# Two-layer masked grouped-query cross-attention with residual layer normalisation over 32 batches

A Trainium2 kernel in raw Bass, and a series of changes to it. Each change is traced through the code, then its result is given.

The kernel runs two attention layers over 32 batches as a software pipeline: each slot `(L, i)` does the softmax and value products of layer `L` for batch `main`, the row maxima of the other layer `O` for `ahead`, the output projection and normalisation of `O` for `post`, and the query and key projections of `L` for `proj`. Queries, keys and maxima are split into three BF16 parts, which the sync engine's DMAs stack into `qs` and `ks` so that six part products and the subtracted maximum come out of one matmul. Every slot walks twelve pieces on the tensor, scalar and vector engines, while GPSIMD computes remainders, residual sums and the reciprocal square root. One PSUM bank, `job`, serves in turn for projections, transposes and maxima, and `take_job_bank` waits for the previous evacuation. All order between engines comes from counted semaphores; the first and last slots are unrolled with guards from `exists`, and the middle ones run in `Fori`.

## The inputs

The reference program's inputs, by name, type and shape:

~~~text
x: float32 [32, 112, 512]
ctx_2048: float32 [32, 375, 512]
mask_Bx1xSxS2_ff0: float32 [32, 1, 112, 375]
L0_xattn_Wq: float32 [512, 512]
L0_xattn_bq: float32 [512]
L0_xattn_Wk: float32 [512, 128]
L0_xattn_bk: float32 [128]
L0_xattn_Wv: float32 [512, 128]
L0_xattn_bv: float32 [128]
L0_xattn_Wo: float32 [512, 512]
L0_xattn_bo: float32 [512]
L0_xattn_gamma: float32 [512]
L0_xattn_beta: float32 [512]
L1_xattn_Wq: float32 [512, 512]
L1_xattn_bq: float32 [512]
L1_xattn_Wk: float32 [512, 128]
L1_xattn_bk: float32 [128]
L1_xattn_Wv: float32 [512, 128]
L1_xattn_bv: float32 [128]
L1_xattn_Wo: float32 [512, 512]
L1_xattn_bo: float32 [512]
L1_xattn_gamma: float32 [512]
L1_xattn_beta: float32 [512]
~~~

## The kernel

This version passes the check below.

~~~python
import concourse.bass as bass
from concourse import mybir
from contextlib import ExitStack
F32 = mybir.dt.float32
BF16 = mybir.dt.bfloat16
U32 = mybir.dt.uint32
I32 = mybir.dt.int32
ALU = mybir.AluOpType
ACT = mybir.ActivationFunctionType
AX_X = mybir.AxisListType.X
B, S, S2, D = 32, 112, 375, 512
NH, NKV, HD = 32, 8, 16
NG = NH // NKV
LAYERS = 2
P = 128
DC = D // P
KC = 3
KCS = S2 // KC
GL = NG * S
SCALE = float(HD) ** -0.5
EPS = 1e-6
LOWEST = -3.0e38
TERMS = [(0, 0), (0, 1), (1, 0), (1, 1), (0, 2), (2, 0)]
NT = len(TERMS)
KT = NT * HD
PARTS = 3
KM = KT + PARTS
MLOADS = 2
MROW = B * S * S2 // (MLOADS * KCS)
PIECES = 12
HALF = PIECES // 2
NPV = PIECES // 2
RING = 6
HEADS_AT = [0, 0, 0, 3, 3, 3, 3, 4, 4, 4, 4, 4]
HEAD0 = [sum(HEADS_AT[:k]) for k in range(PIECES + 1)]
HH = NH // 2
NSTACK = 2 * NT
assert KCS * KC == S2 and HEAD0[-1] == NH and KM <= P and HEAD0[8] == HH
def units(L, i):
    main = i if L == 0 else i - 1
    ahead = i - 1 if L == 0 else i + 1
    post = ahead - 1
    proj = main + 1
    return main, ahead, post, proj
def exists(L, i):
    if i is None:
        return True, True, True, True
    return tuple(0 <= b < B for b in units(L, i))
def need(eng, sem, value):
    if isinstance(value, int) and value <= 0:
        return
    eng.wait_ge(sem, value)
def piece(k):
    half, chunk, pair = k // HALF, (k % HALF) // 2, k % 2
    return chunk, [4 * half + 2 * pair + j for j in range(2)]
def cross_attention_two_layers(nc, xT_d, x_d, ctxT_d, mask_d, mflat_d, W, out):
    with ExitStack() as ctx:
        def sb(name, shape, dt=F32):
            return ctx.enter_context(nc.sbuf_tensor(name, shape, dt))
        def ps(name, shape, dt=F32):
            return ctx.enter_context(nc.psum_tensor(name, shape, dt))
        def sem(name):
            return ctx.enter_context(nc.semaphore(name))
        def per_layer(make, name, *a):
            return [make(f"{name}{L}", *a) for L in range(LAYERS)]
        wq = per_layer(sb, "wq", [P, DC, NG, P])
        wk = per_layer(sb, "wk", [P, DC, P])
        wv = per_layer(sb, "wv", [P, DC, P])
        wo = per_layer(sb, "wo", [P, NG, D])
        bq = per_layer(sb, "bq", [P, NG])
        bqs = per_layer(sb, "bqs", [P, NG])
        bk = per_layer(sb, "bk", [P, 1])
        bv = per_layer(sb, "bv", [KCS, P])
        bo = per_layer(sb, "bo", [S, D])
        gamma = per_layer(sb, "gamma", [S, D])
        beta = per_layer(sb, "beta", [S, D])
        ident = sb("ident", [P, P])
        ident4 = sb("ident4", [S, NG, S])
        negident = sb("negident", [S, S], BF16)
        neghalf = sb("neghalf", [S, 1])
        zero = sb("zero", [S, 1])
        pause = sb("pause", [S, 1])
        mcols = sb("mcols", [KCS, MLOADS])
        mcol = sb("mcol", [KCS, 1])
        mrow = sb("mrow", [1, 2])
        mflag = sb("mflag", [1, 1], I32)
        ctxT = per_layer(sb, "ctxT", [P, DC, S2])
        xT = per_layer(sb, "xT", [P, DC, S])
        xin = sb("xin", [S, D])
        mask = per_layer(sb, "mask", [S, S2])
        qf = sb("qf", [P, GL])
        qr = sb("qr", [P, GL])
        qp = sb("qp", [P, PARTS, GL], BF16)
        kf = sb("kf", [P, S2])
        kr = sb("kr", [P, S2])
        kp = per_layer(sb, "kp", [P, PARTS, S2], BF16)
        qs = per_layer(sb, "qs", [P, NKV, GL], BF16)
        ks = per_layer(sb, "ks", [P, NKV, S2], BF16)
        vs = per_layer(sb, "vs", [KCS, KC, NKV, HD, 2])
        scratch = sb("scratch", [S, S2])
        mx = per_layer(sb, "mx", [S, NH])
        mr = sb("mr", [S, HH])
        mp = sb("mp", [S, PARTS, HH], BF16)
        mT = sb("mT", [PARTS * HH, S], BF16)
        probs = sb("probs", [KCS, RING, 2, GL])
        mbits = probs[:, :, :, :].rearrange("p a b c -> p (a b c)").bitcast(U32)[:, 0:MROW]
        oraw = [sb(f"oraw{h}", [P, GL]) for h in range(2)]
        oc = sb("oc", [P, GL])
        osum = sb("osum", [P, GL])
        orec = sb("orec", [P, GL])
        on = sb("on", [P, GL])
        res = per_layer(sb, "res", [S, D])
        tsum = sb("tsum", [S, D])
        stats = sb("stats", [S, 6])
        mv = sb("mv", [S, 2])
        veps = sb("veps", [S, 1])
        rstd = sb("rstd", [S, 1])
        zg = sb("zg", [S, D])
        y = per_layer(sb, "y", [S, D])
        sc = [ps(f"sc{h}", [P, 2, 512]) for h in range(2)]
        ms = [ps(f"ms{h}", [P, 512]) for h in range(2)]
        pv = ps("pv", [P, 512])
        job = ps("job", [P, 512])
        w_in = sem("w_in")
        mf_in = sem("mf_in")
        consts = sem("consts")
        ids = sem("ids")
        idd = sem("idd")
        flag_col = sem("flag_col")
        flag_row = sem("flag_row")
        flag_ok = sem("flag_ok")
        ctx_in = per_layer(sem, "ctx_in")
        mask_in = per_layer(sem, "mask_in")
        xT_in = sem("xT_in")
        x_in = sem("x_in")
        k_ps = per_layer(sem, "k_ps")
        v_ps = per_layer(sem, "v_ps")
        q_ps = per_layer(sem, "q_ps")
        o_ps = per_layer(sem, "o_ps")
        t_ps = sem("t_ps")
        mt_ps = per_layer(sem, "mt_ps")
        k_evac = per_layer(sem, "k_evac")
        q_evac = per_layer(sem, "q_evac")
        k_p1 = per_layer(sem, "k_p1")
        k_r = per_layer(sem, "k_r")
        k_p2 = per_layer(sem, "k_p2")
        k_p3 = per_layer(sem, "k_p3")
        q_p1 = per_layer(sem, "q_p1")
        q_r = per_layer(sem, "q_r")
        q_p2 = per_layer(sem, "q_p2")
        q_p3 = per_layer(sem, "q_p3")
        v_ready = per_layer(sem, "v_ready")
        xT_ready = sem("xT_ready")
        stack = [[sem(f"stack{L}{h}") for h in range(2)] for L in range(LAYERS)]
        m_rows = [[sem(f"m_rows{L}{h}") for h in range(2)] for L in range(LAYERS)]
        ms_ps = per_layer(sem, "ms_ps")
        m_masked = per_layer(sem, "m_masked")
        max_done = per_layer(sem, "max_done")
        m_part = per_layer(sem, "m_part")
        mt_evac = per_layer(sem, "mt_evac")
        sc_ps = per_layer(sem, "sc_ps")
        exp_done = per_layer(sem, "exp_done")
        pv_ps = per_layer(sem, "pv_ps")
        pv_evac = [[sem(f"pv_evac{L}{h}") for h in range(2)] for L in range(LAYERS)]
        o_in = per_layer(sem, "o_in")
        o_rec = per_layer(sem, "o_rec")
        on_ready = per_layer(sem, "on_ready")
        res_ready = per_layer(sem, "res_ready")
        o_evac = per_layer(sem, "o_evac")
        ln = per_layer(sem, "ln")
        rs_ready = per_layer(sem, "rs_ready")
        zg_ready = per_layer(sem, "zg_ready")
        y_ready = per_layer(sem, "y_ready")
        out_done = sem("out_done")
        NW = 10 * LAYERS
        block = ctx.enter_context(nc.Block())
        @block.sync
        def _(sp):
            def load_ctx(L, b):
                sp.dma_start(ctxT[L][:, :, :].rearrange("p a b -> p (a b)"), ctxT_d[b]).then_inc(ctx_in[L], 16)
            def load_mask(L, b):
                sp.dma_start(mask[L][:, :], mask_d[b]).then_inc(mask_in[L], 16)
            def load_xT(b):
                sp.dma_start(xT[0][:, :, :].rearrange("p a b -> p (a b)"), xT_d[b]).then_inc(xT_in, 16)
            def load_x(b):
                sp.dma_start(xin[:, :], x_d[b]).then_inc(x_in, 16)
            def stack_terms(L, h, dst, src, which, of=range(PARTS)):
                for t, parts in enumerate(TERMS):
                    if parts[which] not in of:
                        continue
                    sp.dma_start(dst[HD * t:HD * t + HD, 4 * h:4 * h + 4, :].rearrange("d g n -> d (g n)"),
                                 src[64 * h:64 * h + 64, parts[which], :]).then_inc(stack[L][h], 16)
            def max_rows(L, h, count):
                need(sp, mt_evac[L], count)
                sp.dma_start(qs[L][KT:KM, 4 * h:4 * h + 4, :].rearrange("p g n -> p (g n)"), mT[:, :])\
                  .then_inc(m_rows[L][h], 16)
            def outputs(L, h, count):
                need(sp, pv_evac[L][h], count)
                for dst, r0 in ((oc, 0), (osum, 1)):
                    sp.dma_start(dst[64 * h:64 * h + 64, :], oraw[h][r0::2, :]).then_inc(o_in[L], 16)
            def slot(L, i, has):
                main, ahead, post, proj = units(L, i)
                m_ok, a_ok, p_ok, j_ok = has
                O = 1 - L
                def count(value):
                    return value if isinstance(value, int) else sp.snap(value)
                mains, projs, aheads = count(main), count(proj), count(ahead)
                projs1, aheads1 = count(proj + 1), count(ahead + 1)
                main_half2 = count(2 * main + 2)
                ahead_half1 = count(2 * ahead + 1)
                post_scores = count(PIECES * ahead)
                queries_proj, queries_ahead = count(2 * proj + 2), count(2 * ahead + 2)
                if a_ok:
                    need(sp, sc_ps[O], post_scores)
                    load_mask(O, aheads)
                if a_ok:
                    need(sp, q_p3[O], queries_ahead)
                    stack_terms(O, 0, qs[O], qp, 0, of=(2,))
                if p_ok:
                    outputs(O, 1, aheads)
                if a_ok:
                    stack_terms(O, 1, ks[O], kp[O], 1)
                if m_ok:
                    max_rows(L, 1, main_half2)
                if a_ok:
                    stack_terms(O, 1, qs[O], qp, 0)
                if L == 0 and j_ok:
                    need(sp, q_ps[0], projs)
                    load_xT(projs)
                if L == 0 and m_ok:
                    need(sp, res_ready[0], mains)
                    load_x(mains)
                if a_ok and not (isinstance(ahead, int) and ahead + 1 >= B):
                    need(sp, v_ps[O], aheads1)
                    load_ctx(O, aheads1)
                if m_ok:
                    if p_ok:
                        need(sp, on_ready[O], aheads)
                    outputs(L, 0, projs)
                if a_ok:
                    max_rows(O, 0, ahead_half1)
                if p_ok and O == 1:
                    need(sp, y_ready[1], aheads)
                    sp.dma_start(out[post], y[1][:, :]).then_inc(out_done, 16)
                if j_ok:
                    need(sp, k_p3[L], projs1)
                    stack_terms(L, 0, ks[L], kp[L], 1)
                    need(sp, q_p1[L], queries_proj)
                    stack_terms(L, 0, qs[L], qp, 0, of=(0,))
                    need(sp, q_p2[L], queries_proj)
                    stack_terms(L, 0, qs[L], qp, 0, of=(1,))
            def load_rows(L):
                for dst, key in ((bv, "bv"), (bo, "bo"), (gamma, "gamma"), (beta, "beta")):
                    n = dst[L].shape[0]
                    sp.dma_start(dst[L][:, :], W[L][key].to_broadcast([n, dst[L].shape[1]])).then_inc(w_in, 16)
            for L in range(LAYERS):
                sp.dma_start(wk[L][:, :, :].rearrange("p a b -> p (a b)"), W[L]["Wk"]).then_inc(w_in, 16)
                load_ctx(L, 0)
                sp.dma_start(wq[L][:, :, :, :].rearrange("p a b c -> p (a b c)"), W[L]["Wq"]).then_inc(w_in, 16)
                sp.dma_start(wv[L][:, :, :].rearrange("p a b -> p (a b)"), W[L]["Wv"]).then_inc(w_in, 16)
                sp.dma_start(wo[L][:, :, :].rearrange("p a b -> p (a b)"), W[L]["Wo"]).then_inc(w_in, 16)
                sp.dma_start(bq[L][:, :], W[L]["bq"]).then_inc(w_in, 16)
                sp.dma_start(bk[L][:, :], W[L]["bk"]).then_inc(w_in, 16)
                load_rows(L)
            for n in range(MLOADS):
                need(sp, flag_col, n)
                sp.dma_start(mbits, mflat_d[n]).then_inc(mf_in, 16)
            sp.wait_ge(consts, 1)
            run(sp, slot)
            sp.wait_ge(out_done, 16 * B)
        @block.gpsimd
        def _(pool):
            nc.gpsimd.memset(ident[:, :], 0.0).then_inc(ids, 1)
            nc.gpsimd.memset(ident4[:, :, :], 0.0).then_inc(ids, 1)
            nc.gpsimd.memset(negident[:, :], 0.0).then_inc(ids, 1)
            nc.gpsimd.memset(zero[:, :], 0.0).then_inc(ids, 1)
            nc.gpsimd.memset(neghalf[:, :], -0.5).then_inc(ids, 1)
            pool.wait_ge(ids, 5)
            nc.gpsimd.affine_select(out=ident[:, :], in_=ident[:, :], compare_op=ALU.not_equal, fill=1.0,
                                    base=0, pattern=[[-1, P]], channel_multiplier=1).then_inc(idd, 1)
            nc.gpsimd.affine_select(out=ident4[:, :, :], in_=ident4[:, :, :], compare_op=ALU.not_equal, fill=1.0,
                                    base=0, pattern=[[0, NG], [-1, S]], channel_multiplier=1).then_inc(idd, 1)
            nc.gpsimd.affine_select(out=negident[:, :], in_=negident[:, :], compare_op=ALU.not_equal, fill=-1.0,
                                    base=0, pattern=[[-1, S]], channel_multiplier=1).then_inc(idd, 1)
            def slot(L, i, has):
                main, ahead, post, proj = units(L, i)
                m_ok, a_ok, p_ok, j_ok = has
                O = 1 - L
                def max_parts(U, h, b):
                    cols = mx[U][:, HH * h:HH * h + HH]
                    done = 4 * (2 * b + h)
                    need(pool, max_done[U], NH * b + HH * (h + 1))
                    if h == 1:
                        need(pool, mt_ps[U], 2 * b + 1)
                    elif m_ok:
                        need(pool, mt_ps[L], 2 * main + 2)
                    nc.gpsimd.tensor_tensor(mp[:, 0, :], cols, zero[:, :].to_broadcast([S, HH]), ALU.add).then_inc(m_part[U], 1)
                    need(pool, m_part[U], done + 1)
                    nc.gpsimd.tensor_tensor(mr[:, :], cols, mp[:, 0, :], ALU.subtract).then_inc(m_part[U], 1)
                    need(pool, m_part[U], done + 2)
                    nc.gpsimd.tensor_tensor(mp[:, 1, :], mr[:, :], zero[:, :].to_broadcast([S, HH]), ALU.add).then_inc(m_part[U], 1)
                    need(pool, m_part[U], done + 3)
                    nc.gpsimd.tensor_tensor(mp[:, 2, :], mr[:, :], mp[:, 1, :], ALU.subtract)\
                      .then_inc(m_part[U], 1)
                if m_ok:
                    max_parts(L, 1, main)
                if p_ok and O == 0:
                    need(pool, x_in, 16 * (post + 1))
                    need(pool, o_evac[0], post)
                    nc.gpsimd.tensor_tensor(res[0][:, :], xin[:, :], bo[0][:, :], ALU.add).then_inc(res_ready[0], 1)
                if j_ok:
                    need(pool, k_p1[L], proj + 1)
                    nc.gpsimd.tensor_tensor(kr[:, :], kf[:, :], kp[L][:, 0, :], ALU.subtract).then_inc(k_r[L], 1)
                    need(pool, k_p2[L], proj + 1)
                    nc.gpsimd.tensor_tensor(kp[L][:, 2, :], kr[:, :], kp[L][:, 1, :], ALU.subtract).then_inc(k_p3[L], 1)
                if p_ok:
                    need(pool, ln[O], 3 * (post + 1))
                    nc.gpsimd.tensor_tensor(rstd[:, :], veps[:, :], neghalf[:, :], ALU.pow).then_inc(rs_ready[O], 1)
                if a_ok:
                    max_parts(O, 0, ahead)
                if a_ok and O == 1:
                    need(pool, y_ready[0], ahead + 1)
                    need(pool, o_evac[1], ahead)
                    nc.gpsimd.tensor_tensor(res[1][:, :], y[0][:, :], bo[1][:, :], ALU.add).then_inc(res_ready[1], 1)
                if j_ok:
                    for h in range(2):
                        cols = slice(GL // 2 * h, GL // 2 * (h + 1))
                        need(pool, q_p1[L], 2 * proj + h + 1)
                        nc.gpsimd.tensor_tensor(qr[:, cols], qf[:, cols], qp[:, 0, cols], ALU.subtract)\
                          .then_inc(q_r[L], 1)
                    for h in range(2):
                        cols = slice(GL // 2 * h, GL // 2 * (h + 1))
                        need(pool, q_p2[L], 2 * proj + h + 1)
                        nc.gpsimd.tensor_tensor(qp[:, 2, cols], qr[:, cols], qp[:, 1, cols], ALU.subtract)\
                          .then_inc(q_p3[L], 1)
            pool.wait_ge(w_in, 16 * NW)
            run(pool, slot)
        @block.scalar
        def _(act):
            def slot(L, i, has):
                main, ahead, post, proj = units(L, i)
                m_ok, a_ok, p_ok, j_ok = has
                O = 1 - L
                def exp(k):
                    if not m_ok:
                        return
                    need(act, sc_ps[L], PIECES * main + k + 1)
                    if k >= RING:
                        need(act, pv_ps[L], NPV * main + (k - RING) // 2 + 1)
                    elif p_ok:
                        need(act, pv_ps[O], NPV * post + (PIECES - RING + k) // 2 + 1)
                    nc.scalar.activation(probs[:, k % RING, :, :], sc[k % 2][0:KCS, :, 0:GL], ACT.Exp)\
                      .then_inc(exp_done[L], 1)
                def pv_out(U, h, b, before):
                    need(act, pv_ps[U], NPV * b + 3 * (h + 1))
                    if before is not None:
                        need(act, o_in[before[0]], 64 * (before[1] + 1))
                    nc.scalar.copy(oraw[h][:, :], pv[:, 0:GL]).then_inc(pv_evac[U][h], 1)
                def m_out(U, h, b, rows):
                    need(act, mt_ps[U], 2 * b + h + 1)
                    if rows is not None:
                        need(act, m_rows[rows[0]][1 - h], 16 * rows[1])
                    nc.scalar.copy(mT[:, :], job[0:PARTS * HH, 0:S]).then_inc(mt_evac[U], 1)
                for k in range(PIECES):
                    if k == 9 and p_ok and O == 0:
                        need(act, t_ps, post + 1)
                        need(act, q_ps[1], post)
                        nc.scalar.copy(xT[1][:, :, :].rearrange("p a b -> p (a b)"), job[:, 0:GL])\
                          .then_inc(xT_ready, 1)
                    exp(k)
                    if k == 0 and p_ok:
                        first, last = isinstance(main, int) and main < 1, isinstance(main, int) and main > B
                        pv_out(O, 1, post, (O, post - 1) if last else None if first else (L, main - 1))
                    if k == 2 and m_ok:
                        m_out(L, 1, main, (L, main + 1))
                    if k == 4 and j_ok:
                        need(act, k_ps[L], proj + 1)
                        if a_ok:
                            need(act, k_r[O], ahead + 1)
                        if m_ok:
                            need(act, stack[L][0], 16 * NSTACK * (main + 1))
                            need(act, stack[L][1], 16 * NSTACK * (main + 1))
                        nc.scalar.activation(kf[:, :], job[:, 0:S2], ACT.Identity, bias=bk[L][:, 0:1])\
                          .then_inc(k_evac[L], 1)
                        need(act, k_evac[L], proj + 1)
                        nc.scalar.copy(kp[L][:, 0, :], kf[:, :]).then_inc(k_p1[L], 1)
                    if k == 5 and j_ok:
                        need(act, k_r[L], proj + 1)
                        nc.scalar.copy(kp[L][:, 1, :], kr[:, :]).then_inc(k_p2[L], 1)
                    if k == 7 and m_ok:
                        pv_out(L, 0, main, (O, post) if p_ok else None)
                    if k == 8 and a_ok:
                        m_out(O, 0, ahead, (L, main + 1) if m_ok else None)
                    if k == 10 and j_ok:
                        need(act, q_ps[L], proj + 1)
                        if a_ok:
                            need(act, q_r[O], 2 * (ahead + 1))
                            need(act, stack[O][0], 16 * NSTACK * (ahead + 1))
                            need(act, stack[O][1], 16 * NSTACK * (ahead + 1))
                        for c in range(NG):
                            nc.scalar.activation(qf[:, S * c:S * c + S], job[:, S * c:S * c + S], ACT.Identity,
                                                 bias=bqs[L][:, c:c + 1], scale=SCALE).then_inc(q_evac[L], 1)
                        for h in range(2):
                            cols = slice(GL // 2 * h, GL // 2 * (h + 1))
                            need(act, q_evac[L], NG * proj + 2 * h + 2)
                            nc.scalar.copy(qp[:, 0, cols], qf[:, cols]).then_inc(q_p1[L], 1)
                if j_ok:
                    for h in range(2):
                        cols = slice(GL // 2 * h, GL // 2 * (h + 1))
                        need(act, q_r[L], 2 * proj + h + 1)
                        nc.scalar.copy(qp[:, 1, cols], qr[:, cols]).then_inc(q_p2[L], 1)
            act.wait_ge(w_in, 16 * NW)
            act.wait_ge(consts, 1 + LAYERS)
            run(act, slot)
        @block.vector
        def _(dve):
            for L in range(LAYERS):
                nc.vector.memset(qs[L][:, :, :].bitcast(U32), 0)
                nc.vector.memset(ks[L][:, :, :], 1.0)
                last = nc.vector.memset(vs[L][:, :, :, :, 1], 1.0)
            last.then_inc(consts, 1)
            dve.wait_ge(w_in, 16 * NW)
            for L in range(LAYERS):
                nc.vector.tensor_scalar(bqs[L][:, :], bq[L][:, :], SCALE, None, ALU.mult).then_inc(consts, 1)
            for n in range(MLOADS):
                dve.wait_ge(mf_in, 16 * (n + 1))
                nc.vector.tensor_reduce(mcols[:, n:n + 1], mbits, AX_X, ALU.max).then_inc(flag_col, 1)
            dve.wait_ge(flag_col, MLOADS)
            nc.vector.tensor_reduce(mcol[:, :], mcols[:, :], AX_X, ALU.max).then_inc(flag_col, 1)
            dve.wait_ge(flag_row, 1)
            nc.vector.tensor_reduce(mrow[:, 0:1], job[0:1, 0:KCS], AX_X, ALU.max).then_inc(flag_ok, 1)
            dve.wait_ge(flag_ok, 1)
            nc.vector.tensor_scalar(mflag[:, :], mrow[:, 0:1], 0.0, None, ALU.is_gt).then_inc(flag_ok, 1)
            def slots(masked):
                def slot(L, i, has):
                    main, ahead, post, proj = units(L, i)
                    m_ok, a_ok, p_ok, j_ok = has
                    O = 1 - L
                    def maximum(hh):
                        need(dve, ms_ps[O], NH * ahead + hh + 1)
                        if masked:
                            nc.vector.tensor_tensor(scratch[:, :], ms[hh % 2][0:S, 0:S2], mask[O][:, :], ALU.add)\
                              .then_inc(m_masked[O], 1)
                            need(dve, m_masked[O], NH * ahead + hh + 1)
                            nc.vector.tensor_reduce(mx[O][:, hh:hh + 1], scratch[:, :], AX_X, ALU.max)\
                              .then_inc(max_done[O], 1)
                            need(dve, max_done[O], NH * ahead + hh + 1)
                        else:
                            nc.vector.tensor_reduce(mx[O][:, hh:hh + 1], ms[hh % 2][0:S, 0:S2], AX_X, ALU.max)\
                              .then_inc(max_done[O], 1)
                    def reciprocal(n):
                        if n == 0:
                            need(dve, o_in[O], 64 * (post + 1))
                        nc.vector.reciprocal(orec[:, S * n:S * n + S], osum[:, S * n:S * n + S])\
                          .then_inc(o_rec[O], 1)
                    for k in range(PIECES):
                        if k == 2 and a_ok:
                            need(dve, v_ps[O], ahead + 1)
                            if p_ok:
                                need(dve, pv_ps[O], NPV * (post + 1))
                            nc.vector.tensor_tensor(
                                vs[O][:, :, :, :, 0], job[0:KCS, 0:KC * P].rearrange("p (c g d) -> p c g d", c=KC, d=HD),
                                bv[O][:, :].rearrange("p (g d) -> p g d", d=HD).unsqueeze(1)
                                .to_broadcast([KCS, KC, NKV, HD]), ALU.add).then_inc(v_ready[O], 1)
                        if k == 7 and p_ok:
                            need(dve, o_ps[O], post + 1)
                            need(dve, res_ready[O], post + 1)
                            nc.vector.tensor_tensor(tsum[:, :], job[0:S, 0:D], res[O][:, :], ALU.add)\
                              .then_inc(o_evac[O], 1)
                        if k == 8 and p_ok:
                            need(dve, rs_ready[O], post + 1)
                            need(dve, zg_ready[O], post + 1)
                            if O == 1:
                                need(dve, out_done, 16 * post)
                            else:
                                need(dve, t_ps, post)
                                need(dve, res_ready[1], post)
                            nc.vector.scalar_tensor_tensor(out=y[O][:, :], in0=zg[:, :], scalar=rstd[:, 0:1], in1=beta[O][:, :],
                                                           op0=ALU.mult, op1=ALU.add).then_inc(y_ready[O], 1)
                        if a_ok:
                            if k == 3:
                                need(dve, mask_in[O], 16 * (ahead + 1))
                        for hh in range(HEAD0[k], HEAD0[k + 1]):
                            if k in (3, 4) and p_ok and hh - HEAD0[k] < 2:
                                reciprocal(2 * (k - 3) + hh - HEAD0[k])
                            if a_ok:
                                maximum(hh)
                        if k == 4 and p_ok:
                            need(dve, o_rec[O], 4 * (post + 1))
                            nc.vector.tensor_tensor(on[:, :], oc[:, :], orec[:, :], ALU.mult)\
                              .then_inc(on_ready[O], 1)
                        if k == 7 and p_ok:
                            need(dve, o_evac[O], post + 1)
                            nc.vector.bn_stats(stats[:, :], tsum[:, :]).then_inc(ln[O], 1)
                            need(dve, ln[O], 3 * post + 1)
                            nc.vector.memset(pause[:, :], 0.0)
                            nc.vector.bn_aggr(mv[:, :], stats[:, :]).then_inc(ln[O], 1)
                            need(dve, ln[O], 3 * post + 2)
                            nc.vector.tensor_scalar(veps[:, :], mv[:, 1:2], EPS, None, ALU.add).then_inc(ln[O], 1)
                            nc.vector.scalar_tensor_tensor(out=zg[:, :], in0=tsum[:, :], scalar=mv[:, 0:1], in1=gamma[O][:, :],
                                                           op0=ALU.subtract, op1=ALU.mult).then_inc(zg_ready[O], 1)
                return slot
            dve.wait_ge(flag_ok, 2)
            any_mask = dve.value_load(mflag[0:1, 0:1], min_val=0, max_val=1)
            with dve.If(any_mask == 0):
                run(dve, slots(False))
            with dve.Else():
                run(dve, slots(True))
        @block.tensor
        def _(pe):
            def slots(masked):
                def slot(L, i, has):
                    main, ahead, post, proj = units(L, i)
                    m_ok, a_ok, p_ok, j_ok = has
                    O = 1 - L
                    job_free = [(q_evac[O], NG * (ahead + 1)) if a_ok else (mt_evac[L], 2 * main + 1) if m_ok else None]
                    def take_job_bank():
                        if job_free[0] is not None:
                            need(pe, *job_free[0])
                    def scores(k):
                        chunk, groups = piece(k)
                        if k == 0 or k == HALF:
                            need(pe, m_rows[L][k // HALF], 16 * (main + 1))
                        if k >= 2:
                            need(pe, exp_done[L], PIECES * main + k - 1)
                        elif p_ok:
                            need(pe, exp_done[O], PIECES * post + PIECES - 1 + k)
                        rows = slice(KCS * chunk, KCS * chunk + KCS)
                        for j, g in enumerate(groups):
                            last = nc.tensor.matmul(sc[k % 2][0:KCS, j, 0:GL], ks[L][0:KM, g, rows], qs[L][0:KM, g, :],
                                                    start=True, stop=not masked)
                            if masked:
                                last = nc.tensor.matmul(sc[k % 2][0:KCS, j, 0:GL], mask[L][:, rows],
                                                        ident4[:, :, :].rearrange("p c l -> p (c l)"),
                                                        start=False, stop=True)
                        last.then_inc(sc_ps[L], 1)
                    def maximum(hh):
                        if hh % HH == 0:
                            need(pe, stack[O][hh // HH], 16 * NSTACK * (ahead + 1))
                        if hh >= 2:
                            need(pe, max_done[O], NH * ahead + hh - 1)
                        elif m_ok:
                            need(pe, max_done[L], NH * main + NH - 1 + hh)
                        g, c = hh // NG, hh % NG
                        nc.tensor.matmul(ms[hh % 2][0:S, 0:S2], qs[O][0:KT, g, S * c:S * c + S], ks[O][0:KT, g, :],
                                         start=True, stop=True).then_inc(ms_ps[O], 1)
                    def values(U, q, b, before):
                        half, chunk = q // KC, q % KC
                        need(pe, exp_done[U], PIECES * b + 2 * q + 2)
                        if q == 0:
                            need(pe, v_ready[U], b + 1)
                            if before is not None:
                                need(pe, pv_evac[before[0]][1], before[1] + 1)
                        if q == KC:
                            need(pe, pv_evac[U][0], b + 1)
                        for j in range(4):
                            last = nc.tensor.matmul(pv[32 * j:32 * j + 32, 0:GL], vs[U][:, chunk, 4 * half + j, :, :].rearrange("s d two -> s (d two)"),
                                                    probs[:, (2 * q + j // 2) % RING, j % 2, :],
                                                    start=(chunk == 0), stop=(chunk == KC - 1))
                        last.then_inc(pv_ps[U], 1)
                    def max_columns(U, h, b):
                        take_job_bank()
                        need(pe, m_part[U], 4 * (2 * b + h + 1))
                        nc.tensor.matmul(job[0:PARTS * HH, 0:S], mp[:, :, :].rearrange("p a b -> p (a b)"), negident[:, :],
                                         start=True, stop=True).then_inc(mt_ps[U], 1)
                        job_free[0] = (mt_evac[U], 2 * b + h + 1)
                    def project_values(chunks):
                        if 0 in chunks:
                            take_job_bank()
                            need(pe, ctx_in[O], 16 * (ahead + 1))
                        for c in chunks:
                            for t in range(DC):
                                last = nc.tensor.matmul(job[0:KCS, P * c:P * c + P], ctxT[O][:, t, KCS * c:KCS * c + KCS],
                                                        wv[O][:, t, :], start=(t == 0), stop=(t == DC - 1))
                        if KC - 1 in chunks:
                            last.then_inc(v_ps[O], 1)
                            job_free[0] = (v_ready[O], ahead + 1)
                    def project_keys(chunks):
                        if 0 in chunks:
                            take_job_bank()
                            need(pe, ctx_in[L], 16 * (proj + 1))
                        for t in chunks:
                            last = nc.tensor.matmul(job[:, 0:S2], wk[L][:, t, :], ctxT[L][:, t, :],
                                                    start=(t == 0), stop=(t == DC - 1))
                        if DC - 1 in chunks:
                            last.then_inc(k_ps[L], 1)
                            job_free[0] = (k_evac[L], proj + 1)
                    def project_outputs(heads):
                        if 0 in heads:
                            take_job_bank()
                            need(pe, on_ready[O], post + 1)
                        for c in heads:
                            last = nc.tensor.matmul(job[0:S, 0:D], on[:, S * c:S * c + S], wo[O][:, c, :],
                                                    start=(c == 0), stop=(c == NG - 1))
                        if NG - 1 in heads:
                            last.then_inc(o_ps[O], 1)
                            job_free[0] = (o_evac[O], post + 1)
                    def transpose_rows():
                        take_job_bank()
                        need(pe, y_ready[0], post + 1)
                        for t in range(DC):
                            last = nc.tensor.transpose(job[:, S * t:S * t + S], y[0][:, P * t:P * t + P], ident[0:S, 0:S])
                        last.then_inc(t_ps, 1)
                        job_free[0] = (xT_ready, post + 1)
                    def project_queries(heads):
                        if 0 in heads:
                            take_job_bank()
                            if L == 0:
                                need(pe, xT_in, 16 * (proj + 1))
                            else:
                                need(pe, xT_ready, proj + 1)
                        for c in heads:
                            for t in range(DC):
                                last = nc.tensor.matmul(job[:, S * c:S * c + S], wq[L][:, t, c, :], xT[L][:, t, :],
                                                        start=(t == 0), stop=(t == DC - 1))
                        if NG - 1 in heads:
                            last.then_inc(q_ps[L], 1)
                    for k in range(PIECES):
                        head = iter(range(HEAD0[k], HEAD0[k + 1]) if a_ok else ())
                        def next_maximum(n=1):
                            for hh in [h for _, h in zip(range(n), head)]:
                                maximum(hh)
                        if m_ok:
                            scores(k)
                        if k == 0 and a_ok:
                            project_values((0,))
                        if k == 2 and m_ok:
                            max_columns(L, 1, main)
                        next_maximum()
                        if k == 1 and a_ok:
                            project_values((1, 2))
                        if k == 3 and j_ok:
                            project_keys((0, 1))
                        if k == 4 and j_ok:
                            project_keys((3,))
                        if k == 5 and p_ok:
                            project_outputs((0,))
                        if k == 6 and p_ok:
                            project_outputs((2,))
                        if k == 9 and j_ok:
                            project_queries((0,))
                        if k == 10 and j_ok:
                            project_queries((2,))
                        next_maximum()
                        if k == 0 and p_ok:
                            values(O, NPV - 1, post, None)
                        if k >= 2 and k % 2 == 0 and m_ok:
                            values(L, (k - 2) // 2, main, (O, post) if p_ok else None)
                        next_maximum()
                        if k == 3 and j_ok:
                            project_keys((2,))
                        if k == 5 and p_ok:
                            project_outputs((1,))
                        if k == 6 and p_ok:
                            project_outputs((3,))
                        if k == 8 and a_ok:
                            max_columns(O, 0, ahead)
                        if k == 9 and j_ok:
                            project_queries((1,))
                        if k == 10 and j_ok:
                            project_queries((3,))
                        next_maximum(NH)
                        if k == 8 and p_ok and O == 0:
                            transpose_rows()
                return slot
            pe.wait_ge(idd, 3)
            pe.wait_ge(w_in, 16 * NW)
            pe.wait_ge(flag_col, MLOADS + 1)
            nc.tensor.transpose(job[0:1, 0:KCS], mcol[:, :], ident[0:KCS, 0:KCS]).then_inc(flag_row, 1)
            pe.wait_ge(flag_ok, 2)
            any_mask = pe.value_load(mflag[0:1, 0:1], min_val=0, max_val=1)
            with pe.If(any_mask == 0):
                run(pe, slots(False))
            with pe.Else():
                run(pe, slots(True))
def run(eng, slot):
    FIRST, STEADY, LAST = -1, 3, B - 2
    for i in range(FIRST, STEADY):
        for L in range(LAYERS):
            slot(L, i, exists(L, i))
    with eng.Fori(STEADY, LAST) as i:
        for L in range(LAYERS):
            slot(L, i, exists(L, None))
    for i in range(LAST, B + 2):
        for L in range(LAYERS):
            slot(L, i, exists(L, i))
def kernel(**inputs):
    import numpy as np
    import concourse.bacc as bacc
    from concourse.bass_utils import run_bass_kernel_spmd
    nc = bacc.Bacc("TRN2", target_bir_lowering=False, num_devices=1)
    arrays = {}
    def put(name, a):
        a = np.ascontiguousarray(a)
        arrays["in_" + name] = a
        return nc.dram_tensor("in_" + name, a.shape, mybir.dt.from_np(a.dtype), kind="ExternalInput").ap()
    x = np.asarray(inputs["x"])
    c = np.asarray(inputs["ctx_2048"])
    m = np.asarray(inputs["mask_Bx1xSxS2_ff0"])
    xT_d = put("xT", x.reshape(B, S, DC, P).transpose(0, 3, 2, 1).reshape(B, P, DC * S))
    x_d = put("x", x)
    ctxT_d = put("ctxT", c.reshape(B, S2, DC, P).transpose(0, 3, 2, 1).reshape(B, P, DC * S2))
    mask_d = put("mask", m.reshape(B, S, S2))
    mflat_d = put("mask_bits", m.reshape(MLOADS, KCS, MROW).view(np.uint32))
    W = []
    for L in range(LAYERS):
        w = {k: np.asarray(inputs[f"L{L}_xattn_{k}"])
             for k in ("Wq", "bq", "Wk", "bk", "Wv", "bv", "Wo", "bo", "gamma", "beta")}
        W.append({
            "Wq": put(f"Wq{L}", w["Wq"].reshape(DC, P, 2, 4, NG, HD).transpose(1, 0, 4, 2, 5, 3).reshape(P, DC * D)),
            "Wk": put(f"Wk{L}", w["Wk"].reshape(DC, P, 2, 4, HD).transpose(1, 0, 2, 4, 3).reshape(P, DC * P)),
            "Wv": put(f"Wv{L}", w["Wv"].reshape(DC, P, P).transpose(1, 0, 2).reshape(P, DC * P)),
            "Wo": put(f"Wo{L}", w["Wo"].reshape(NKV, NG, HD, D).transpose(0, 2, 1, 3).reshape(P, NG * D)),
            "bq": put(f"bq{L}", w["bq"].reshape(2, 4, NG, HD).transpose(0, 3, 1, 2).reshape(P, NG)),
            "bk": put(f"bk{L}", w["bk"].reshape(2, 4, HD).transpose(0, 2, 1).reshape(P, 1)),
            "bv": put(f"bv{L}", w["bv"].reshape(1, P)),
            "bo": put(f"bo{L}", w["bo"].reshape(1, D)),
            "gamma": put(f"gamma{L}", w["gamma"].reshape(1, D)),
            "beta": put(f"beta{L}", w["beta"].reshape(1, D)),
        })
    out = nc.dram_tensor("out", (B, S, D), F32, kind="ExternalOutput").ap()
    cross_attention_two_layers(nc, xT_d, x_d, ctxT_d, mask_d, mflat_d, W, out)
    r = run_bass_kernel_spmd(nc, [arrays], core_ids=[0])
    return r.results[0]["out"]
~~~

## The check

Each version is built for the chip and then run in the instruction-level simulator with its race detector on. The run must end, and the outputs must be finite and agree with the reference within bounds. A version can fail by a data race (a PSUM bank conflict among them), a semaphore race, a deadlock, NaN or inf, wrong values, a read of memory that it has not written, or a refusal by the build. The simulator fills memory that was never written with NaN and refuses most reads of bytes that still belong to an earlier tile.

## Change 1, to the kernel above

This one passes the check and is taken as given; a later change starts from it.

~~~diff
--- before.py
+++ after.py
@@ -294,11 +294,11 @@
                         need(pool, mt_ps[U], 2 * b + 1)
                     elif m_ok:
                         need(pool, mt_ps[L], 2 * main + 2)
-                    nc.gpsimd.tensor_tensor(mp[:, 0, :], cols, zero[:, :].to_broadcast([S, HH]), ALU.add).then_inc(m_part[U], 1)
+                    nc.gpsimd.tensor_copy(mp[:, 0, :], cols).then_inc(m_part[U], 1)
                     need(pool, m_part[U], done + 1)
                     nc.gpsimd.tensor_tensor(mr[:, :], cols, mp[:, 0, :], ALU.subtract).then_inc(m_part[U], 1)
                     need(pool, m_part[U], done + 2)
-                    nc.gpsimd.tensor_tensor(mp[:, 1, :], mr[:, :], zero[:, :].to_broadcast([S, HH]), ALU.add).then_inc(m_part[U], 1)
+                    nc.gpsimd.tensor_copy(mp[:, 1, :], mr[:, :]).then_inc(m_part[U], 1)
                     need(pool, m_part[U], done + 3)
                     nc.gpsimd.tensor_tensor(mp[:, 2, :], mr[:, :], mp[:, 1, :], ALU.subtract)\
                       .then_inc(m_part[U], 1)
~~~

## Change 2, on top of change 1

~~~diff
--- before.py
+++ after.py
@@ -78,7 +78,6 @@
         ident4 = sb("ident4", [S, NG, S])
         negident = sb("negident", [S, S], BF16)
         neghalf = sb("neghalf", [S, 1])
-        zero = sb("zero", [S, 1])
         pause = sb("pause", [S, 1])
         mcols = sb("mcols", [KCS, MLOADS])
         mcol = sb("mcol", [KCS, 1])
@@ -209,7 +208,7 @@
                 main_half2 = count(2 * main + 2)
                 ahead_half1 = count(2 * ahead + 1)
                 post_scores = count(PIECES * ahead)
-                queries_proj, queries_ahead = count(2 * proj + 2), count(2 * ahead + 2)
+                queries_proj, queries_before, queries_ahead = count(2 * proj + 2), count(2 * proj), count(2 * ahead + 2)
                 if a_ok:
                     need(sp, sc_ps[O], post_scores)
                     load_mask(O, aheads)
@@ -225,7 +224,7 @@
                 if a_ok:
                     stack_terms(O, 1, qs[O], qp, 0)
                 if L == 0 and j_ok:
-                    need(sp, q_ps[0], projs)
+                    need(sp, q_ps[0], queries_before)
                     load_xT(projs)
                 if L == 0 and m_ok:
                     need(sp, res_ready[0], mains)
@@ -273,9 +272,8 @@
             nc.gpsimd.memset(ident[:, :], 0.0).then_inc(ids, 1)
             nc.gpsimd.memset(ident4[:, :, :], 0.0).then_inc(ids, 1)
             nc.gpsimd.memset(negident[:, :], 0.0).then_inc(ids, 1)
-            nc.gpsimd.memset(zero[:, :], 0.0).then_inc(ids, 1)
             nc.gpsimd.memset(neghalf[:, :], -0.5).then_inc(ids, 1)
-            pool.wait_ge(ids, 5)
+            pool.wait_ge(ids, 4)
             nc.gpsimd.affine_select(out=ident[:, :], in_=ident[:, :], compare_op=ALU.not_equal, fill=1.0,
                                     base=0, pattern=[[-1, P]], channel_multiplier=1).then_inc(idd, 1)
             nc.gpsimd.affine_select(out=ident4[:, :, :], in_=ident4[:, :, :], compare_op=ALU.not_equal, fill=1.0,
@@ -364,7 +362,7 @@
                 for k in range(PIECES):
                     if k == 9 and p_ok and O == 0:
                         need(act, t_ps, post + 1)
-                        need(act, q_ps[1], post)
+                        need(act, q_ps[1], 2 * post)
                         nc.scalar.copy(xT[1][:, :, :].rearrange("p a b -> p (a b)"), job[:, 0:GL])\
                           .then_inc(xT_ready, 1)
                     exp(k)
@@ -391,19 +389,19 @@
                         pv_out(L, 0, main, (O, post) if p_ok else None)
                     if k == 8 and a_ok:
                         m_out(O, 0, ahead, (L, main + 1) if m_ok else None)
-                    if k == 10 and j_ok:
-                        need(act, q_ps[L], proj + 1)
-                        if a_ok:
+                    if k >= 10 and j_ok:
+                        h = k - 10
+                        cols = slice(GL // 2 * h, GL // 2 * (h + 1))
+                        need(act, q_ps[L], 2 * proj + h + 1)
+                        if a_ok and h == 0:
                             need(act, q_r[O], 2 * (ahead + 1))
                             need(act, stack[O][0], 16 * NSTACK * (ahead + 1))
                             need(act, stack[O][1], 16 * NSTACK * (ahead + 1))
-                        for c in range(NG):
+                        for c in range(2 * h, 2 * h + 2):
                             nc.scalar.activation(qf[:, S * c:S * c + S], job[:, S * c:S * c + S], ACT.Identity,
                                                  bias=bqs[L][:, c:c + 1], scale=SCALE).then_inc(q_evac[L], 1)
-                        for h in range(2):
-                            cols = slice(GL // 2 * h, GL // 2 * (h + 1))
-                            need(act, q_evac[L], NG * proj + 2 * h + 2)
-                            nc.scalar.copy(qp[:, 0, cols], qf[:, cols]).then_inc(q_p1[L], 1)
+                        need(act, q_evac[L], NG * proj + 2 * h + 2)
+                        nc.scalar.copy(qp[:, 0, cols], qf[:, cols]).then_inc(q_p1[L], 1)
                 if j_ok:
                     for h in range(2):
                         cols = slice(GL // 2 * h, GL // 2 * (h + 1))
@@ -462,12 +460,12 @@
                                 vs[O][:, :, :, :, 0], job[0:KCS, 0:KC * P].rearrange("p (c g d) -> p c g d", c=KC, d=HD),
                                 bv[O][:, :].rearrange("p (g d) -> p g d", d=HD).unsqueeze(1)
                                 .to_broadcast([KCS, KC, NKV, HD]), ALU.add).then_inc(v_ready[O], 1)
-                        if k == 7 and p_ok:
+                        if k == 6 and p_ok:
                             need(dve, o_ps[O], post + 1)
                             need(dve, res_ready[O], post + 1)
                             nc.vector.tensor_tensor(tsum[:, :], job[0:S, 0:D], res[O][:, :], ALU.add)\
                               .then_inc(o_evac[O], 1)
-                        if k == 8 and p_ok:
+                        if k == 7 and p_ok:
                             need(dve, rs_ready[O], post + 1)
                             need(dve, zg_ready[O], post + 1)
                             if O == 1:
@@ -489,7 +487,7 @@
                             need(dve, o_rec[O], 4 * (post + 1))
                             nc.vector.tensor_tensor(on[:, :], oc[:, :], orec[:, :], ALU.mult)\
                               .then_inc(on_ready[O], 1)
-                        if k == 7 and p_ok:
+                        if k == 6 and p_ok:
                             need(dve, o_evac[O], post + 1)
                             nc.vector.bn_stats(stats[:, :], tsum[:, :]).then_inc(ln[O], 1)
                             need(dve, ln[O], 3 * post + 1)
@@ -613,8 +611,8 @@
                             for t in range(DC):
                                 last = nc.tensor.matmul(job[:, S * c:S * c + S], wq[L][:, t, c, :], xT[L][:, t, :],
                                                         start=(t == 0), stop=(t == DC - 1))
-                        if NG - 1 in heads:
-                            last.then_inc(q_ps[L], 1)
+                            if c % 2 == 1:
+                                last.then_inc(q_ps[L], 1)
                     for k in range(PIECES):
                         head = iter(range(HEAD0[k], HEAD0[k + 1]) if a_ok else ())
                         def next_maximum(n=1):
~~~

The change signals `q_ps` per pair of heads, evacuates queries in two pieces, moves the vector engine's output and normalisation steps one piece earlier, and removes `zero`. Two things are to be checked: whether every wait on `q_ps` counts two increments per batch, and whether the tensor engine can reach `o_ps` without any `max_done` that the vector engine gives only after its wait on `o_ps`.

`q_ps` is awaited in three lines: `need(sp, q_ps[0], queries_before)` with `2 * proj`, `need(act, q_ps[1], 2 * post)`, and `need(act, q_ps[L], 2 * proj + h + 1)`. All count two per batch. In slot `L` = 0, `i` = -1, `proj` and `h` are 0, so the third asks for 1, given by head 1 at piece 9. The tensor engine goes on to heads 2 and 3 at piece 10 with no wait between. They write columns 224 to 447 of `job` on 128 partitions while the scalar engine reads columns 0 to 111. `job` is one 2 KiB bank, and the Trainium skill (PSUM — Partial Sum Buffer) says two engines in one bank and quadrant collide even at disjoint columns. Nothing orders this read after head 3: a data race.

The second place also breaks. The vector engine waits for `o_ps` at piece 6 after nine maxima. The tensor engine issues `project_outputs((3,))` after head 11, which needs ten. That circle needs `p_ok`, first true three slots later, so the race comes first.

Verdict: it fails with a data race.

Result: the version failed with a data race.

~~~text
PsumBankConflict: PSUM bank conflict (core 0): Activation READ(job) and the earlier PE WRITE(job) both use PSUM bank 7, partitions 0-31, and nothing orders them: the earlier instruction is PE instruction #21 and engine Activation is only synchronized with PE instructions through #13. Two engines may not access one 2048-byte PSUM bank within the same 32-partition quadrant at the same time, reads included and whether or not their bytes overlap (here partitions 0-127 on PE and 0-127 on Activation): the bank is one single-ported RAM per partition and the hardware does not arbitrate. On trn2 the NEFF runs to completion and NRT reports TRAINIUM_NC_ERROR_TYPE_PSUM_COLLISION (NRT_EXEC_COMPLETED_WITH_ERR, code 1004), a colliding read can return corrupted data and a colliding Activation or DVE write is mostly dropped; measured for every pairing of a PE write, an Activation read or write and a DVE read or write in one block, clean across quadrants and across banks. Order the two with a semaphore wait, or put them on different banks. (neuron-cc's scheduler fences such pairs, in a pass concourse does not run; Tile serializes the accesses to each PSUM bank.)
[cut]
~~~

## Change 3, to the kernel above

~~~diff
--- before.py
+++ after.py
@@ -613,8 +613,8 @@
                             for t in range(DC):
                                 last = nc.tensor.matmul(job[:, S * c:S * c + S], wq[L][:, t, c, :], xT[L][:, t, :],
                                                         start=(t == 0), stop=(t == DC - 1))
-                        if NG - 1 in heads:
-                            last.then_inc(q_ps[L], 1)
+                            if c % 2 == 1:
+                                last.then_inc(q_ps[L], 1)
                     for k in range(PIECES):
                         head = iter(range(HEAD0[k], HEAD0[k + 1]) if a_ok else ())
                         def next_maximum(n=1):
~~~

The change makes `project_queries` increment `q_ps` after each odd head, twice per batch, instead of once after the last head. Two things are to be checked: whether `q_ps[L]` at `proj + 1` means all four heads are in `job` when the scalar engine reads it, and whether the `q_ps` waits before `xT[0]` and `xT[1]` are overwritten mean their last readers have finished.

`project_queries` writes four heads of 112 columns into `job`, and the new lines increment `q_ps` after heads 1 and 3. The scalar engine still waits with `need(act, q_ps[L], proj + 1)`. In slot `L` = 0, `i` = -1, `proj` is 0, and head 1 at piece 9 already gives the 1. The tensor engine continues with heads 2 and 3 at piece 10, and no wait there concerns the scalar engine. So the scalar engine reads columns 0 to 111 while columns 224 to 447 of the same 2 KiB bank are written, on all 128 partitions. By the Trainium skill (PSUM — Partial Sum Buffer) that collides, and columns 224 to 447 can then be read unfinished. It is a data race.

The waits before `xT[0]` and `xT[1]` are overwritten are short too, but other waits cover them. `load_xT` follows `max_rows(L, 1, main_half2)`, and the `xT[1]` copy follows `t_ps`. Both descend from tensor-engine work issued after the earlier queries, and matmuls complete in program order (Trainium skill, TensorE: Matmul & The Clock Gate).

Verdict: it fails with a data race.

Result: the version failed with a data race.

~~~text
PsumBankConflict: PSUM bank conflict (core 0): Activation READ(job) and the earlier PE WRITE(job) both use PSUM bank 7, partitions 0-31, and nothing orders them: the earlier instruction is PE instruction #18 and engine Activation is only synchronized with PE instructions through #13. Two engines may not access one 2048-byte PSUM bank within the same 32-partition quadrant at the same time, reads included and whether or not their bytes overlap (here partitions 0-127 on PE and 0-127 on Activation): the bank is one single-ported RAM per partition and the hardware does not arbitrate. On trn2 the NEFF runs to completion and NRT reports TRAINIUM_NC_ERROR_TYPE_PSUM_COLLISION (NRT_EXEC_COMPLETED_WITH_ERR, code 1004), a colliding read can return corrupted data and a colliding Activation or DVE write is mostly dropped; measured for every pairing of a PE write, an Activation read or write and a DVE read or write in one block, clean across quadrants and across banks. Order the two with a semaphore wait, or put them on different banks. (neuron-cc's scheduler fences such pairs, in a pass concourse does not run; Tile serializes the accesses to each PSUM bank.)
[cut]
~~~

## Change 4, to the kernel above

~~~diff
--- before.py
+++ after.py
@@ -394,21 +394,15 @@
                     if k == 10 and j_ok:
                         need(act, q_ps[L], proj + 1)
                         if a_ok:
-                            need(act, q_r[O], 2 * (ahead + 1))
-                            need(act, stack[O][0], 16 * NSTACK * (ahead + 1))
-                            need(act, stack[O][1], 16 * NSTACK * (ahead + 1))
+                            need(act, q_r[O], ahead + 1)
                         for c in range(NG):
                             nc.scalar.activation(qf[:, S * c:S * c + S], job[:, S * c:S * c + S], ACT.Identity,
                                                  bias=bqs[L][:, c:c + 1], scale=SCALE).then_inc(q_evac[L], 1)
-                        for h in range(2):
-                            cols = slice(GL // 2 * h, GL // 2 * (h + 1))
-                            need(act, q_evac[L], NG * proj + 2 * h + 2)
-                            nc.scalar.copy(qp[:, 0, cols], qf[:, cols]).then_inc(q_p1[L], 1)
-                if j_ok:
-                    for h in range(2):
-                        cols = slice(GL // 2 * h, GL // 2 * (h + 1))
-                        need(act, q_r[L], 2 * proj + h + 1)
-                        nc.scalar.copy(qp[:, 1, cols], qr[:, cols]).then_inc(q_p2[L], 1)
+                        need(act, q_evac[L], NG * (proj + 1))
+                        nc.scalar.copy(qp[:, 0, :], qf[:, :]).then_inc(q_p1[L], 1)
+                    if k == 11 and j_ok:
+                        need(act, q_r[L], proj + 1)
+                        nc.scalar.copy(qp[:, 1, :], qr[:, :]).then_inc(q_p2[L], 1)
             act.wait_ge(w_in, 16 * NW)
             act.wait_ge(consts, 1 + LAYERS)
             run(act, slot)
@@ -417,7 +411,8 @@
             for L in range(LAYERS):
                 nc.vector.memset(qs[L][:, :, :].bitcast(U32), 0)
                 nc.vector.memset(ks[L][:, :, :], 1.0)
-                last = nc.vector.memset(vs[L][:, :, :, :, 1], 1.0)
+                nc.vector.memset(vs[L][:, :, :, :, 1], 1.0)
+            last = nc.vector.memset(mp[:, :, :], 0.0)
             last.then_inc(consts, 1)
             dve.wait_ge(w_in, 16 * NW)
             for L in range(LAYERS):
~~~

The change writes the first two query parts with one copy each, drops the `stack[O]` waits, lowers the `q_r` thresholds, and zeroes `mp` at the start. Two things are to be checked: whether the `q_p1`, `q_p2` and `q_r` increments match the thresholds awaited on every engine, and whether the DMAs reading `qp` for layer `O` have finished before `qp` is overwritten.

GPSIMD still handles queries in two halves: each waits with `need(pool, q_p1[L], 2 * proj + h + 1)`, writes 224 columns of `qr` and increments `q_r`. The scalar engine now increments `q_p1` once per batch. In slot `L` = 0, `i` = -1, `proj` is 0: half 0 sees 1, writes `qr[:, 0:224]` and raises `q_r[0]` to 1, while half 1 waits for 2. At piece 11 the scalar engine's `need(act, q_r[L], proj + 1)` asks for 1 and passes, and it copies `qr[:, :]`, all 448 columns. Columns 224 to 447 have never been written.

A second fault lies behind it. GPSIMD and the sync engine both need `q_p1[0]` at 2, which only batch 1 can give, and the tensor engine gets there only past `stack[0][0]`, which the stopped sync engine feeds. The copy's wait is already met, so the unwritten read comes first.

For `qp`, heads 0 and 16 wait on the tensor engine for all twelve DMAs of each `stack[O]` half, in pieces 3 and 8. `q_ps[L]` follows in piece 10, so that overwrite is ordered.

Verdict: it reads memory that it has not written, or goes out of bounds.

Result: the version read memory that it had not written, or went out of bounds.

~~~text
RuntimeError: Attempt to read data for sbuf tensor qr (id: 46) accessed memory that's partially uninitialized
~~~
